# A change to a kernel

A Trainium2 kernel in raw Bass for eight cores. Each change is traced through the code before it is run; then its result is given, and at the end why.

## The inputs

From the reference program:

~~~python
kernel_name = 'mk_seq_preln_d1_jaxref_1024_75665b'
def setup_inputs(seed: int = 0):
    np.random.seed(seed)
    _w = jnp.asarray
    def _L0_attn_setup():
        import jax, jax.numpy as jnp
        import numpy as np
        HEADS = 16
        NUM_CHUNKS = 8
        key = jax.random.key(seed)
        ks = jax.random.split(key, 6)
        B, T, C = (4, 4096, 1024)
        s = 1.0 / np.sqrt(C)
        x = jax.random.normal(ks[0], (B, T, C), jnp.float32)
        Wqkv = jax.random.normal(ks[1], (3 * C, C), jnp.float32) * s
        Wout = jax.random.normal(ks[2], (C, C), jnp.float32) * s
        bout = jnp.zeros((C,), jnp.float32)
        Wl1 = jax.random.normal(ks[3], (64, 1), jnp.float32)
        bl1 = jnp.zeros((64,), jnp.float32)
        Wl2 = jax.random.normal(ks[4], (HEADS, 64), jnp.float32) * 0.125
        bl2 = jnp.zeros((HEADS,), jnp.float32)
        return dict(x=x, Wqkv=Wqkv, Wout=Wout, bout=bout, Wl1=Wl1, bl1=bl1, Wl2=Wl2, bl2=bl2)
    _L0_attn_in = _L0_attn_setup()
    def _L0_ffn_setup():
        import jax, jax.numpy as jnp
        import numpy as np
        HIDDEN_SIZE = 1024
        NUM_EXPERTS = 8
        MOE_INTERMEDIATE_SIZE = 1408
        NUM_EXPERTS_PER_TOK = 2
        SHARED_EXPERT_INTERMEDIATE_SIZE = 2816
        B, T = (2, 1024)
        W_SCALE = 0.02
        key = jax.random.key(seed)
        ks = jax.random.split(key, 8)
        H, E, I, SI = (HIDDEN_SIZE, NUM_EXPERTS, MOE_INTERMEDIATE_SIZE, SHARED_EXPERT_INTERMEDIATE_SIZE)
        return {'x': jax.random.normal(ks[0], (B, T, H), jnp.float32), 'gate_w': jax.random.normal(ks[1], (E, H), jnp.float32) * W_SCALE, 'experts_gate_up': jax.random.normal(ks[2], (E, 2 * I, H), jnp.float32) * W_SCALE, 'experts_down': jax.random.normal(ks[3], (E, H, I), jnp.float32) * W_SCALE, 'shared_gate_w': jax.random.normal(ks[4], (SI, H), jnp.float32) * W_SCALE, 'shared_up_w': jax.random.normal(ks[5], (SI, H), jnp.float32) * W_SCALE, 'shared_down_w': jax.random.normal(ks[6], (H, SI), jnp.float32) * W_SCALE, 'shared_expert_gate_w': jax.random.normal(ks[7], (1, H), jnp.float32) * W_SCALE}
    _L0_ffn_in = _L0_ffn_setup()
    _d = {
        "L0_attn_x": _L0_attn_in["x"],
        "L0_attn_Wqkv": _L0_attn_in["Wqkv"],
        "L0_attn_Wout": _L0_attn_in["Wout"],
        "L0_attn_bout": _L0_attn_in["bout"],
        "L0_attn_Wl1": _L0_attn_in["Wl1"],
        "L0_attn_bl1": _L0_attn_in["bl1"],
        "L0_attn_Wl2": _L0_attn_in["Wl2"],
        "L0_attn_bl2": _L0_attn_in["bl2"],
        "L0_ffn_gate_w": _L0_ffn_in["gate_w"],
        "L0_ffn_experts_gate_up": _L0_ffn_in["experts_gate_up"],
        "L0_ffn_experts_down": _L0_ffn_in["experts_down"],
        "L0_ffn_shared_gate_w": _L0_ffn_in["shared_gate_w"],
        "L0_ffn_shared_up_w": _L0_ffn_in["shared_up_w"],
        "L0_ffn_shared_down_w": _L0_ffn_in["shared_down_w"],
        "L0_ffn_shared_expert_gate_w": _L0_ffn_in["shared_expert_gate_w"],
    }
    _x0 = _d["L0_attn_x"]
    _d["L0_attn_x"] = jax.random.normal(jax.random.fold_in(jax.random.key(seed), 1), (8, 2048, 1024), dtype=_x0.dtype)
    del _x0
    return _d
~~~

## The kernel

This version passes the check below. Parts that the changes do not touch are left out, as marked.

~~~python
import contextlib
import numpy as np
import concourse.bass as bass
import concourse.mybir as mybir
from concourse.bass_utils import run_bass_kernel_spmd
F32 = mybir.dt.float32
BF16 = mybir.dt.bfloat16
I32 = mybir.dt.int32
U32 = mybir.dt.uint32
AF = mybir.ActivationFunctionType
ALU = mybir.AluOpType
AX = mybir.AxisListType
T = 2048
C = 1024
KC = 8
NT = 16
NP = 8
NG = 32
E = 8
I_MOE = 1408
# ... lines 21 to 27 stand in the diff
ROW = sum(NPIECE)
NW = 768
OOB = 4095
CORDER = (1, 6, 2, 5, 3, 4)
B_HI = 0
B_XL = 0
B_XN = 6144
B_WQK = 8192
B_V = 24576
B_LO = 33792
B_WOUT = B_LO
# ... lines 39 to 46 left out
B_WV = B_XNT2 + 8192
# ... lines 48 to 55 left out
K_BI = 23
K_LE = 62
# ... lines 58 to 64 stand in the diff
    d_wqk = nc.dram_tensor("wqk", [128, 16384], F32, kind="ExternalInput")
    d_wv = nc.dram_tensor("wv", [128, 8192], F32, kind="ExternalInput")
    d_wout = nc.dram_tensor("wout", [128, 8192], F32, kind="ExternalInput")
    d_ffnw = [nc.dram_tensor(f"ffnw{q}", [NW, NPIECE[q]], F32, kind="ExternalInput")
              for q in range(3)]
    d_edw = nc.dram_tensor("edw", [256, ROW], F32, kind="ExternalInput")
    d_shw = nc.dram_tensor("shw", [256, ROW], F32, kind="ExternalInput")
    d_gw = nc.dram_tensor("gw", [128, KC * NE], F32, kind="ExternalInput")
    d_bout = nc.dram_tensor("boutp", [128, C], F32, kind="ExternalInput")
    d_idn = nc.dram_tensor("idn", [128, 128], F32, kind="ExternalInput")
    d_onesf = nc.dram_tensor("onesf", [128, 128], F32, kind="ExternalInput")
    d_ups = nc.dram_tensor("ups", [128, 128], F32, kind="ExternalInput")
    d_wl1t = nc.dram_tensor("wl1t", [1, 64], F32, kind="ExternalInput")
# ... lines 78 to 90 stand in the diff
    IDB = nc.alloc_sbuf_tensor("idb", [128, 128], BF16)
    UPS = nc.alloc_sbuf_tensor("upss", [128, 128], BF16)
    GW = nc.alloc_sbuf_tensor("gwsb", [128, KC * NE], F32)
    LGA = nc.alloc_sbuf_tensor("lga", [128, NT * NE], F32)
# ... lines 95 to 104 left out
    PB = [nc.alloc_psum_tensor(f"pb{i}", [128, 512], F32) for i in range(8)]
    def bfv(off, n, p=128):
        return BIG[0:p, off:off + n]
    def f32v(off, nf, p=128):
        return BIG[0:p, off:off + 2 * nf].bitcast(F32)
    WQK = bfv(B_WQK, 16384)
    WV = bfv(B_WV, 8192)
    WOUT = bfv(B_WOUT, 8192)
# ... lines 113 to 128 left out
    WS = bfv(0, B_XNT2)
    HI = B_HI
    LO = B_LO
    LOGP = f32v(B_XN2, 2048, 1)
    H1 = f32v(B_XN2 + 4096, 2048, 65)
    def sc(off, n, p=128):
        return BIG[0:p, B_SCR + off:B_SCR + off + n]
    def scf(off, nf, p=128):
        return BIG[0:p, B_SCR + off:B_SCR + off + 2 * nf].bitcast(F32)
# ... lines 138 to 140 left out
    f0 = 13312
    CST = scf(f0, N_CST)
# ... lines 143 to 148 left out
    TE = scf(f0, NBLK * 8)
# ... lines 150 to 154 left out
    MX1, MX2, TM, SGT, RC16, SM16, PO1, PO2 = V16
# ... lines 156 to 159 left out
    NEX, NB, CB, ST8 = V8
    EB = scf(f0, NBLK + 1)
    f0 += 80
    DE = scf(f0, NBLK + 1)
    f0 += 80
    WUP = sc(f0, 80).bitcast(U32)
    f0 += 80
    WDN = sc(f0, 80).bitcast(U32)
# ... lines 168 to 183 stand in the diff
    b1, b2, b3 = [B_XNT2 + i * 4096 for i in (1, 2, 3)]
    XG = [bfv(b1, 1024), bfv(b1 + 1024, 1024)] + [sc(i * 1024, 1024) for i in range(4)]
    XTB = [bfv(b1 + 2048, 1024), bfv(b1 + 3072, 1024)]
# ... lines 187 to 192 stand in the diff
        return ap.rearrange("p (t e) -> p t e", e=e)
    LG3 = v3(LGA[:], NE)
    KDE = CST[:, K_DE:K_DE + 8]
    K128 = CST[:, K_K128:K_K128 + 15]
    KBI = CST[:, K_BI:K_BI + NBLK]
    KLE = v3(CST[:, K_LE:K_LE + 64])
# ... lines 199 to 206 stand in the diff
    assert len(ORDER) == NBLK
    def slot(b):
        return ORDER[b][0]
    def nth(b):
        return ORDER[b][1]
    def blk(b):
        return nth(b) if slot(b) == 0 else NBLK - 1 - nth(b)
    def after(b):
        rest = [j for j in range(b + 1, NBLK) if slot(j) == slot(b)]
        return rest[0] if rest else None
# ... lines 217 to 222 stand in the diff
        return tg * 22 + i
    def sh_base(i):
        return (HI, i) if i < 11 else (LO, i - 11)
    SLICES = [(k, q, c0, c1) for k in range(6) for q, c0, c1 in (
# ... lines 227 to 246 left out
    QC = ((0, 4), (4, 4), (8, 3))
# ... lines 248 to 250 left out
    SCHED = [("ls", 0), ("ls", 1), ("ln", 0), ("lx", 0), ("ls", 2), ("ln", 1), ("lx", 1),
             ("ls", 3), ("ln", 2), ("lx", 2), ("ln", 3), ("lx", 3), ("lam", 0)]
# ... lines 253 to 303 left out
    for kind, lo, hi in (("lx", 0, NT), ("ln", 0, NT), ("ls", 0, NT)):
# ... lines 305 to 309 left out
    for tg in range(4):
        for i in range(22):
# ... lines 312 to 314 left out
            if i == 1 and tg:
                SCHED.append(("sd", tg - 1))
            if tg == 0:
                SCHED += late.get(i, [])
            for at, item in (((0, 8), "soft"), ((0, 12), "top2"), ((1, 4), "ranks"),
# ... lines 320 to 325 stand in the diff
    assert [it[1:] for it in SCHED if it[0] == "fx"] == [
        (t_, hf) for t_ in range(NT) for hf in (0, 1)]
    a_uses, t7_uses = [], []
    for it in SCHED:
        k_ = it[0]
# ... lines 331 to 348 left out
    def o_bank(it):
        return PB[a_of[it] % 2] if it[1] < 12 else PB[4 + it[2]]
    def s_bank(u, hp):
        return PB[3 + (2 * u + hp) % 3]
# ... lines 353 to 366 stand in the diff
        S = {nm: stack.enter_context(nc.semaphore(nm)) for nm in names}
        block = stack.enter_context(nc.Block())
        @block.sync
        def _(eng):
            def load_xl(t):
                if t >= 7:
                    eng.wait_ge(S["ln1"], t - 2)
                eng.dma_start(XL[(t - 4) % 3], d_x[t * 128:(t + 1) * 128, :]
                              ).then_inc(S["sXL%d" % ((t - 4) % 3)], 16)
# ... lines 376 to 383 left out
            def store_x2(t):
                eng.wait_ge(S["x2"], 2 * t + 2)
                eng.dma_start(d_out[t * 128:(t + 1) * 128, :], XR[t % 4]
# ... lines 387 to 389 left out
                              ).then_inc(S["sX%d" % t], 16)
# ... lines 391 to 409 stand in the diff
                elif it[0] == "l2n" and it[1] + 4 < NT:
                    load_xr(it[1] + 4)
            eng.wait_ge(S["sg"], 1)
            eng.wait_ge(S["att"], NG)
# ... lines 414 to 423 stand in the diff
            eng.dma_start(WQK[:, 0:2048], d_wqk[:, 0:2048]).then_inc(S["sQK0"], 16)
            eng.dma_start(WQK[:, 2048:4096], d_wqk[:, 2048:4096]).then_inc(S["sQK1"], 16)
# ... lines 426 to 435 stand in the diff
                k, q, c0, c1 = SLICES[i]
# ... lines 437 to 446 stand in the diff
                eng.wait_ge(S["ke" if which else "qe"], g + 1)
# ... lines 448 to 450 left out
                eng.tensor_tensor(SQ[i % 4], x, x, ALU.mult).then_inc(S["sq"], 1)
            def bound(g):
                eng.wait_ge(S["bm"], 2 * g + 2)
                if g >= 2:
                    eng.wait_ge(S["negb"], g - 1)
# ... lines 456 to 465 stand in the diff
                eng.tensor_tensor(XR[t % 4], XR[t % 4], BOUT, ALU.add
                                  ).then_inc(S["xrb"], 1)
            conv = 0
            for it in SCHED:
# ... lines 470 to 475 left out
                elif it[0] == "step":
                    g = it[1]
                    if 7 <= g < 11:
# ... lines 479 to 501 stand in the diff
                    t = it[1]
# ... lines 503 to 515 left out
                elif it[0] == "sc":
                    tg, i = it[1:]
# ... lines 518 to 564 stand in the diff
                o = (LO if slot(b) else HI) + (0, P1, P2)[q]
                eng.indirect_dma_start(
                    WS[:, o:o + NPIECE[q]], None, d_wb[q][:],
                    bass.IndirectOffsetOnAxis(ap=col, axis=0),
                    bounds_check=last_row, oob_is_err=False
                ).then_inc(S["sW%s%d" % ("abc"[q], slot(b))], 16)
            def scatter(b):
                eng.wait_ge(S["rye"], 2 * b + 2)
                if b:
                    eng.wait_ge(S["sSA"], 16 * b)
# ... lines 575 to 598 stand in the diff
                eng.wait_ge(S["ru"], 3 * b + 1)
# ... lines 600 to 607 left out
                if b:
                    eng.wait_ge(S["rd"], 2 * b)
# ... lines 610 to 615 stand in the diff
            scatter(NBLK - 1)
            eng.wait_ge(S["sSA"], 16 * NBLK)
        @block.tensor
        def _(eng):
            def mm(out, lhsT, rhs, start, stop):
                return eng.matmul(out, lhsT, rhs, start=start, stop=stop,
                                  skip_group_check=True)
# ... lines 623 to 632 left out
            def lam(part):
                if part == 1:
                    eng.wait_ge(S["sLM"], 48)
# ... lines 636 to 646 left out
            def q_or_k(which, g):
                s_, p = g // 8, g % 8
                b = bank_a(("qk"[which], g))
# ... lines 650 to 656 stand in the diff
                           XNT[s_ % 2][:, kc * 512:(kc + 1) * 512], kc == 0, kc == KC - 1)
                m.then_inc(S["kmm" if which else "qmm"], 1)
            def bound(which, g):
# ... lines 660 to 663 left out
                if i == 0:
                    eng.wait_ge(S["sW"], 16)
                mm(PB[2][:], ONESF[:], SQ[i % 4], True, True).then_inc(S["bmm"], 1)
# ... lines 667 to 709 left out
            def v_unit(s_, j):
# ... lines 711 to 717 stand in the diff
                    m = mm(b[:], XNT[s_ % 2][:, x0:x0 + 128], WV[:, o:o + 512],
                           kc == 0, kc == KC - 1)
                m.then_inc(S["vmm"], 1)
            def out_proj(t_, hf):
# ... lines 722 to 724 left out
                else:
                    b = o_bank(("o", t_, hf))
                    if t_ == 12:
                        eng.wait_ge(S["exp"], 4 * NG)
# ... lines 729 to 735 stand in the diff
                           WOUT[:, o:o + 512], kc == 0, kc == KC - 1)
                m.then_inc(S["omm"], 1)
            def s_chunk(tg, i):
                c = i_c(tg, i)
                base, j = sh_base(i)
# ... lines 741 to 747 stand in the diff
                    eng.wait_ge(S["qe"], NG)
# ... lines 749 to 754 left out
                m.then_inc(S["sg"], 1)
# ... lines 756 to 760 left out
                for kc in range(KC):
                    o = base + gu_off(j, kc, 1)
                    m = mm(PB[2 + c % 2][:], WS[:, o:o + 128],
                           XNT2[tg][:, kc * 512:(kc + 1) * 512], kc == 0, kc == KC - 1)
# ... lines 765 to 777 stand in the diff
                    t, hf = j // 2, j % 2
                    if i >= 4:
                        eng.wait_ge(S["sde"], i - 3)
# ... lines 781 to 787 left out
            def ranks():
                eng.wait_ge(S["rsel"], 1)
                eng.wait_ge(S["sde"], 8)
                eng.wait_ge(S["sUP"], 16)
                mm(PB[4][:, 0:128], UPS[:], SELT, True, False)
                for s_ in range(1, 16):
                    n = (16 - s_) * 8
                    mm(PB[4][:, s_ * 8:128], ONESF[:], SELT[:, 0:n], False, s_ == 15)
                for t in range(16):
# ... lines 797 to 806 stand in the diff
                    t_ = it[1]
                    o = bank_7(it)[:].bitcast(BF16)
                    if t_ == 0:
                        eng.wait_ge(S["sID"], 16)
# ... lines 811 to 831 left out
                elif k_ == "fx":
# ... lines 833 to 837 left out
                    for i in range(4):
                        c0 = (hf * 4 + i) * 128
# ... lines 840 to 856 left out
            def t_bank(use):
                i = t_of[use]
                if i >= 2:
                    nm, val = t_done(t_uses[i - 2])
                    eng.wait_ge(S[nm], val)
                else:
                    eng.wait_ge(S["sde"], 32)
# ... lines 864 to 871 left out
            def h_t(b, q):
                o = t_bank(("h", b, q))
                eng.wait_ge(S["rh"], 3 * b + q + 1)
                c0, nq = QC[q]
# ... lines 876 to 879 left out
            def gate_up(b, q):
                k = 3 * b + q
                w = QC[q][1] * 128
                base = LO if slot(b) else HI
# ... lines 884 to 890 stand in the diff
                    eng.wait_ge(S["rh"], k - 1)
# ... lines 892 to 895 left out
                for up, bank_ in ((0, gb), (1, ub)):
                    for kc in range(KC):
                        o = base + gu_off(4 * q, kc, up)
                        m = mm(bank_[:, 0:w], xt[:, kc * 128:(kc + 1) * 128],
                               WS[:, o:o + w], kc == 0, kc == KC - 1)
# ... lines 901 to 907 stand in the diff
                        eng.wait_ge(S["rye"], 2 * b - 1 + hf)
                    else:
                        eng.wait_ge(S["sde"], 32)
# ... lines 911 to 931 left out
        def _(eng):
# ... lines 933 to 942 left out
            def lam_a(part):
# ... lines 944 to 946 left out
                elif part == 1:
                    eng.wait_ge(S["sLM"], 48)
# ... lines 949 to 952 left out
                else:
                    eng.wait_ge(S["l2"], 1)
                    act(LCOL[:], PB[3][:, 0:256], AF.Exp, scale=-1.0).then_inc(S["lexp"], 1)
            for it in SCHED:
# ... lines 957 to 1022 left out
                elif k_ == "soft":
                    eng.wait_ge(S["ge"], NT)
                    eng.wait_ge(S["rd1"], 1)
                    act(SGT, LG3[:, :, 8], AF.Exp, scale=-1.0).then_inc(S["rsg"], 1)
                    act(EX, T1, AF.Exp).then_inc(S["rex"], 1)
                elif k_ == "sc":
                    c = i_c(*it[1:])
                    eng.wait_ge(S["sg"], c + 1)
                    if c >= 2:
                        eng.wait_ge(S["sh"], c - 1)
                    act(SGB[c % 2], PB[c % 2][:], AF.Silu).then_inc(S["ssil"], 1)
# ... lines 1034 to 1056 left out
        def _(eng):
            def tt_(out, a, b, op):
                return eng.tensor_tensor(out, a, b, op)
            def ts1(out, a, s, op):
                return eng.tensor_single_scalar(out, a, s, op)
            def red(out, a, op):
                return eng.tensor_reduce(out, a, AX.X, op)
            def over_t(a):
                return a.unsqueeze(1).broadcast_to((128, 16, 8))
# ... lines 1066 to 1079 left out
            SC3, T13, OH13, OH23, POS3, EX3 = [
                v3(a) for a in (SC, T1, OH1, OH2, POS, EX)]
            def top2():
                eng.wait_ge(S["rsg"], 1)
# ... lines 1084 to 1086 left out
                eng.wait_ge(S["rex"], 1)
# ... lines 1088 to 1115 left out
                tt_(SELT, OH1, OH2, ALU.add).then_inc(S["rsel"], 1)
            def places():
                eng.wait_ge(S["rrk"], 1)
# ... lines 1119 to 1135 left out
                tt_(CB, CB, ST8, ALU.subtract)
                eng.drain()
                tt_(CB, CB, KG39, ALU.add)
# ... lines 1139 to 1162 stand in the diff
                eng.drain()
                red(EB[:, 0:n], v3(TE), ALU.add)
                eng.drain()
                ts1(EB[:, 0:n], EB[:, 0:n], 7.0, ALU.min)
# ... lines 1167 to 1176 left out
                eng.drain().then_inc(S["rtab"], 1)
            def s_sum(i):
# ... lines 1179 to 1182 left out
                ts1(xa_of(t)[:, hf * 512:(hf + 1) * 512], PB[4 + i % 4][:],
                    SGT[:, t:t + 1], ALU.mult).then_inc(S["sde"], 1)
            for it in SCHED:
                k_ = it[0]
                if k_ == "lam":
                    if it[1] == 0:
                        eng.wait_ge(S["iota"], 1)
                        ts1(LOGP, LOGP, 1.0, ALU.add).then_inc(S["ip1"], 1)
# ... lines 1191 to 1220 left out
                elif k_ == "k":
# ... lines 1222 to 1226 left out
                    eng.tensor_copy(KR[g % 3], PB[a_of[it] % 2][:]).then_inc(S["ke"], 1)
# ... lines 1228 to 1237 left out
                elif k_ == "av":
# ... lines 1239 to 1247 left out
                    tt_(ATN[g % 2][:, c * 256:(c + 1) * 256].rearrange(
                            "p (a d) -> p a d", d=64),
                        ps[:, :, 0:64], RC[:].unsqueeze(2).broadcast_to((128, 4, 64)),
                        ALU.mult).then_inc(S["atn"], 1)
# ... lines 1252 to 1269 left out
                elif k_ == "o":
# ... lines 1271 to 1274 left out
                    tt_(x, o_bank(it)[:], x, ALU.add).then_inc(S["x2"], 1)
# ... lines 1276 to 1281 left out
                elif k_ == "soft":
                    eng.wait_ge(S["ge"], NT)
                    eng.wait_ge(S["sCN"], 32)
                    red(MX1, LG3[:, :, 0:8], ALU.max)
                    eng.drain()
                    tt_(T13, LG3[:, :, 0:8], over_e(MX1), ALU.subtract).then_inc(S["rd1"], 1)
                elif k_ == "top2":
# ... lines 1289 to 1294 stand in the diff
                    c = i_c(*it[1:])
# ... lines 1296 to 1304 left out
            def h_evict(b, q):
                c0, nq = QC[q]
# ... lines 1307 to 1312 left out
            def h_mul(b, q):
                k = 3 * b + q
                c0, nq = QC[q]
# ... lines 1316 to 1318 left out
                    eng.wait_ge(S["ht"], k - 2)
# ... lines 1320 to 1326 stand in the diff
                        eng.wait_ge(S["sSA"], 16 * (b - 3))
# ... lines 1328 to 1335 stand in the diff
                    h_evict(b - 1, 2)
# ... lines 1337 to 1354 left out
def prep_in_maps(inputs):
# ... lines 1356 to 1369 left out
    for hf in (0, 1):
        cols = slice(hf * I_MOE, (hf + 1) * I_MOE)
# ... lines 1372 to 1374 left out
    for e in range(E + 2):
# ... lines 1376 to 1378 left out
        rowsw[e * 128:(e + 1) * 128] = np.concatenate(parts + [_chunked_fm(dnt[e])], axis=1)
    cst = np.zeros((128, N_CST), np.float32)
    cst[:, K_DE:K_DE + 8] = 8 - np.arange(8)
    cst[:, K_K128:K_K128 + 15] = 128 * np.arange(1, 16)
# ... lines 1383 to 1395 stand in the diff
        ffnw1=np.ascontiguousarray(rowsw[128:896, P1:P2]),
        ffnw2=np.ascontiguousarray(rowsw[128:896, P2:ROW]),
        edw=np.concatenate([rowsw[0:128], rowsw[896:1024]], axis=0),
        shw=np.ascontiguousarray(rowsw[1024:]),
        gw=_chunked_fm(np.concatenate([g["L0_ffn_gate_w"],
                                       g["L0_ffn_shared_expert_gate_w"].reshape(1, C)],
                                      axis=0).T),
        boutp=np.ascontiguousarray(np.broadcast_to(g["L0_attn_bout"], (128, C))),
        idn=np.eye(128, dtype=np.float32),
        onesf=np.ones((128, 128), np.float32),
        ups=np.triu(np.ones((128, 128), np.float32), 1),
# ... lines 1407 to 1413 stand in the diff
    return o[0:T]
# ... lines 1415 to 1420 left out
    return np.stack(outs, axis=0).astype(np.float32)
~~~

## The check

Each version is built for the chip and then run in the instruction-level simulator with its race detector on. The run must end, and the outputs must be finite and agree with the reference within bounds. A version can fail by a data race, a semaphore race, a deadlock, NaN or inf, wrong values, a read of memory that it has not written, or a refusal by the build. The simulator fills memory that was never written with NaN and refuses most reads of bytes that still belong to an earlier tile.

## Change 1, to the kernel above

~~~diff
--- before.py
+++ after.py
@@ -21,7 +21,7 @@
 NE = 9
 NCORE = 8
 NBLK = 39
-SPL = 20
+SPL = 21
 NPIECE = (8192, 14336, 11264)
 P1 = NPIECE[0]
 P2 = NPIECE[0] + NPIECE[1]
@@ -58,7 +58,9 @@
 K_ROWM = 126
 K_GE = 127
 K_G39 = 135
-N_CST = 144
+K_NT = 143
+K_PT = 144
+N_CST = 146
 def build_nc():
     nc = bass.Bass("TRN2", target_bir_lowering=False)
     d_x = nc.dram_tensor("x", [T, C], F32, kind="ExternalInput")
@@ -78,13 +80,13 @@
     d_bl1 = nc.dram_tensor("bl1c", [64, 1], F32, kind="ExternalInput")
     d_wl2t = nc.dram_tensor("wl2t", [65, 16], F32, kind="ExternalInput")
     d_cst = nc.dram_tensor("cst", [128, N_CST], F32, kind="ExternalInput")
-    d_rows = nc.dram_tensor("rows0", [128, 64], I32, kind="ExternalInput")
-    d_tab0 = nc.dram_tensor("tab0", [NBLK * 128, 2], I32, kind="ExternalInput")
+    d_rows = nc.dram_tensor("rows0", [128, 16], I32, kind="ExternalInput")
+    d_iota = nc.dram_tensor("iota0", [128, 128], F32, kind="ExternalInput")
+    d_val = nc.dram_tensor("val0", [128, 192], F32, kind="ExternalInput")
     d_zero = nc.dram_tensor("zrows", [128, C], F32, kind="ExternalInput")
     d_out = nc.dram_tensor("out", [T + 128, C], F32, kind="ExternalOutput")
     d_wb = [nc.dram_tensor(f"wb{q}", [NW, NPIECE[q]], BF16) for q in range(2)] + [d_ffnw[2]]
     d_xn = nc.dram_tensor("xnd", [T + 128, C], BF16)
-    d_tab = nc.dram_tensor("tabd", [NBLK * 128, 2], I32)
     BIG = nc.alloc_sbuf_tensor("big", [128, B_END], BF16)
     IDN32 = nc.alloc_sbuf_tensor("idn32", [128, 128], F32)
     ONESF = nc.alloc_sbuf_tensor("onesf_sb", [128, 128], BF16)
@@ -168,16 +170,23 @@
     f0 += 80
     TE2 = scf(f0, NBLK + 1)
     f0 += 80
-    PIDX = sc(f0, 64).bitcast(U32)
+    ROWSU = sc(f0, 32).bitcast(U32)
+    ROWSI = sc(f0, 32).bitcast(I32)
+    f0 += 32
+    BLS = scf(f0, 32)
     f0 += 64
-    ROWSI = sc(f0, 128).bitcast(I32)
-    ROWSF = sc(f0, 128).bitcast(F32)
-    ROWSU = sc(f0, 128).bitcast(U32)
+    SLS = scf(f0, 32)
+    f0 += 64
+    W32 = scf(f0, 32)
+    f0 += 64
+    VAL = sc(f0, 192)
+    f0 += 192
+    IOB = sc(f0, 128)
     f0 += 128
-    IXW = sc(f0, 4 * NBLK)
-    IXI = IXW.bitcast(U32)
-    IXF = IXW.bitcast(F32)
-    f0 += 4 * NBLK
+    IXU = sc(f0, 80).bitcast(U32)
+    f0 += 80
+    IXW = scf(f0, NBLK + 1)
+    f0 += 80
     SELT = sc(f0, 128)
     f0 += 128
     assert B_SCR + f0 <= B_END, (B_SCR + f0, B_END)
@@ -187,6 +196,9 @@
     HB = bfv(b2, I_MOE)
     HTB = bfv(b2 + 2048, I_MOE)
     YB = [f32v(b3, 1024), f32v(b3 + 2048, 1024), scf(4096, 1024), scf(6144, 1024)]
+    OHS = [bfv(b1 + i * 1664, 512) for i in (0, 1)]
+    OHB = [bfv(b1 + i * 1664 + 512, 4 * NBLK) for i in (0, 1)]
+    TBR = [bfv(b1 + i * 1664 + 704, 24 * NBLK) for i in (0, 1)]
     def xa_of(t):
         return XA[t % 2] if t < 14 else YB[t - 14]
     def v3(ap, e=8):
@@ -199,8 +211,10 @@
     KROWM = CST[:, K_ROWM:K_ROWM + 1]
     KGE = CST[:, K_GE:K_GE + 8]
     KG39 = CST[:, K_G39:K_G39 + 8]
+    KNT = CST[:, K_NT:K_NT + 1]
+    KPT = CST[:, K_PT:K_PT + 1]
     ORDER = [(0, 0), (0, 1), (0, 2)]
-    for k in range(SPL - 1):
+    for k in range(NBLK - SPL):
         ORDER.append((1, k))
         if k + 3 < SPL:
             ORDER.append((0, k + 3))
@@ -217,6 +231,11 @@
     def may_need(b):
         j = blk(b)
         return range(1, min(j, 6) + 1) if slot(b) == 0 else range(max(1, j - 31), 7)
+    def cols(c0, c1):
+        n = -(-(c1 - c0) // 4096)
+        w = (c1 - c0) // n
+        return [(c0 + i * w, c0 + (i + 1) * w if i < n - 1 else c1) for i in range(n)]
+    NPC = [len(cols(0, n)) for n in NPIECE]
     def xl_of(t):
         return XR[t] if t < 4 else XL[(t - 4) % 3]
     def i_c(tg, i):
@@ -320,6 +339,12 @@
                              ((1, 6), "places"), ((1, 10), "steps")):
                 if (tg, i) == at:
                     SCHED.append((item,))
+            if tg == 2 and 4 <= i < 12:
+                SCHED.append(("tb", i - 4))
+            if tg == 2 and 5 <= i < 13:
+                SCHED.append(("tm", i - 5))
+            if (tg, i) == (2, 14):
+                SCHED.append(("tf",))
     SCHED.append(("sd", 3))
     for kind in ("l2", "l2n", "g"):
         assert [it[1] for it in SCHED if it[0] == kind] == list(range(NT)), kind
@@ -353,14 +378,14 @@
     names = ("sIN", "sQK0", "sQK1", "sQK2", "sQK3", "sWV", "sWO", "sW", "sPA",
              "sPB", "sPC", "sLA", "sLB", "sLC", "sXL0", "sXL1", "sXL2", "sX0", "sX1", "sX2", "sX3",
              "sXR0", "sXR1", "sXR2", "sXR3", "sS20", "sS21", "sS22", "sS23", "sBO", "sXN0", "sXN1", "sZ", "sZP",
-             "sCN", "sTS", "sIX", "sG0", "sG1", "sG2", "sG3", "sG4", "sG5", "sID", "sUP", "sLM", "sWa0", "sWa1", "sWb0", "sWb1",
+             "sCN", "sCB", "sG0", "sG1", "sG2", "sG3", "sG4", "sG5", "sID", "sUP", "sLM", "sWa0", "sWa1", "sWb0", "sWb1",
              "sWc0", "sWc1", "sSA", "sSH0", "sSH1",
              "sCV0", "sCV1", "sCV2", "sCV3", "sCV4", "sCV5",
              "iota", "ip1", "logp", "l1", "rel", "hone", "l2", "lexp", "lcol",
              "ls", "ln1", "lx", "lxe", "qmm", "qe", "kmm", "ke", "sq", "bmm", "bm", "prd",
              "negb", "st", "exp", "av", "atn", "atm", "att", "vmm", "ve", "omm", "x2", "xrb",
              "l2s", "ln2", "fx", "fxe", "gmm", "ge", "xc",
-             "rd1", "rex", "rsg", "rsel", "rrk", "rpos", "rtab",
+             "rd1", "rex", "rsg", "rsel", "rrk", "rpos", "rtab", "tbd", "tm", "tf",
              "sg", "su", "ssil", "sh", "sd", "sde",
              "xt", "xte", "rg", "ru", "rsil", "rh", "ht", "hte", "rd", "rye")
     with contextlib.ExitStack() as stack:
@@ -391,19 +416,17 @@
             for (dst, src) in ((WL1T[:], d_wl1t[:]), (BL1[:], d_bl1[:]),
                                (WL2T[:], d_wl2t[:])):
                 eng.dma_start(dst, src).then_inc(S["sLM"], 16)
+            for t in (4, 5, 6):
+                load_xl(t)
             for (dst, src) in ((IDN32[:], d_idn[:]), (GW[:], d_gw[:])):
                 eng.dma_start(dst, src).then_inc(S["sIN"], 16)
             for it in SCHED:
-                if it[0] == "ln" and it[1] == 1:
-                    for t in (4, 5, 6):
-                        load_xl(t)
-                elif it[0] == "ln" and 4 <= it[1] < NT - 3:
+                if it[0] == "ln" and 4 <= it[1] < NT - 3:
                     load_xl(it[1] + 3)
                 elif it[0] == "step" and it[1] == 5:
                     eng.dma_start(BOUT, d_bout[:]).then_inc(S["sBO"], 16)
                     for t in range(4):
                         load_xr(t)
-                    eng.dma_start(d_tab[:], d_tab0[:]).then_inc(S["sZ"], 16)
                     eng.dma_start(d_out[T:T + 128, :], d_zero[:]).then_inc(S["sZ"], 16)
                 elif it[0] == "o" and it[2] == 1:
                     store_x2(it[1])
@@ -414,10 +437,6 @@
             eng.wait_ge(S["lxe"], NT)
             eng.dma_start(CST, d_cst[:]).then_inc(S["sCN"], 16)
             eng.dma_start(ROWSI, d_rows[:]).then_inc(S["sCN"], 16)
-            eng.wait_ge(S["sTS"], 512)
-            eng.dma_start(IXW.bitcast(I32).rearrange("p (b k) -> p b k", k=2),
-                          d_tab[:].rearrange("(b p) k -> p b k", p=128)
-                          ).then_inc(S["sIX"], 16)
         @block.gpsimd
         def _(eng):
             eng.dma_start(IDB[:], d_idn[:]).then_inc(S["sID"], 16)
@@ -426,10 +445,13 @@
             eng.dma_start(ONESF[:], d_onesf[:]).then_inc(S["sW"], 16)
             eng.iota(LOGP, [[1, T]], channel_multiplier=0,
                      allow_small_or_imprecise_dtypes=True).then_inc(S["iota"], 1)
-            eng.dma_start(WV, d_wv[:]).then_inc(S["sWV"], 16)
+            for c0, c1 in cols(0, 8192):
+                eng.dma_start(WV[:, c0:c1], d_wv[:, c0:c1]).then_inc(S["sWV"], 16)
             eng.dma_start(WQK[:, 4096:8192], d_wqk[:, 4096:8192]).then_inc(S["sQK2"], 16)
-            eng.dma_start(WQK[:, 8192:16384], d_wqk[:, 8192:16384]).then_inc(S["sQK3"], 16)
-            eng.dma_start(WOUT, d_wout[:]).then_inc(S["sWO"], 16)
+            for c0, c1 in cols(8192, 16384):
+                eng.dma_start(WQK[:, c0:c1], d_wqk[:, c0:c1]).then_inc(S["sQK3"], 16)
+            for c0, c1 in cols(0, 8192):
+                eng.dma_start(WOUT[:, c0:c1], d_wout[:, c0:c1]).then_inc(S["sWO"], 16)
             eng.dma_start(UPS[:], d_ups[:]).then_inc(S["sUP"], 16)
             eng.dma_start(d_xn[T:T + 128, :], d_zero[:]).then_inc(S["sZP"], 16)
             def convert(i):
@@ -437,10 +459,13 @@
                 rows = slice((CORDER[k] - 1) * 128, CORDER[k] * 128)
                 eng.dma_start(d_wb[q][rows, c0:c1], d_ffnw[q][rows, c0:c1]
                               ).then_inc(S["sCV%d" % k], 16)
+            def load_w(o, src, c0, c1, sem):
+                for a, b in cols(c0, c1):
+                    eng.dma_start(bfv(o + a, b - a), src[:, a:b]).then_inc(S[sem], 16)
             def add_shared(t):
                 eng.wait_ge(S["sde"], 2 * t + 2)
                 eng.indirect_dma_start(
-                    d_out[:], bass.IndirectOffsetOnAxis(ap=ROWSU[:, 4 * t:4 * t + 1], axis=0),
+                    d_out[:], bass.IndirectOffsetOnAxis(ap=ROWSU[:, t:t + 1], axis=0),
                     xa_of(t), None, compute_op=ALU.add).then_inc(S["sSH%d" % (t % 2)], 16)
             def square(which, g):
                 i = 2 * g + which
@@ -456,10 +481,10 @@
                 eng.tensor_tensor(PRD[g % 2][:], MXB[g % 2][:, 0:2], MXB[g % 2][:, 2:4],
                                   ALU.mult).then_inc(S["prd"], 1)
             def gather(b):
-                k = 2 * blk(b)
+                k = blk(b)
                 eng.indirect_dma_start(
                     XG[b % 6], None, d_xn[:],
-                    bass.IndirectOffsetOnAxis(ap=IXI[:, k:k + 1], axis=0)
+                    bass.IndirectOffsetOnAxis(ap=IXU[:, k:k + 1], axis=0)
                 ).then_inc(S["sG%d" % (b % 6)], 16)
             def add_bout(t):
                 eng.wait_ge(S["sXR%d" % (t % 4)], 16 * (t // 4 + 1))
@@ -479,23 +504,20 @@
                         if g == 7:
                             eng.wait_ge(S["sBO"], 16)
                         add_bout(g - 7)
-                    if 2 <= g < 26:
+                    if 8 <= g < 32 and g % 2 == 0:
                         eng.wait_ge(S["st"], 2 * (g - 1))
                         convert(conv)
                         conv += 1
                     if g == 24:
                         eng.wait_ge(S["ln1"], NT)
                         eng.wait_ge(S["lx"], NT)
-                        eng.dma_start(bfv(B_HI, P1), d_shw[0:128, 0:P1]
-                                      ).then_inc(S["sPA"], 16)
+                        load_w(HI, d_shw[0:128, :], 0, P1, "sPA")
                     if g == 32:
                         eng.wait_ge(S["kmm"], NG)
-                        eng.dma_start(bfv(B_HI + P1, P2 - P1), d_shw[0:128, P1:P2]
-                                      ).then_inc(S["sPB"], 16)
+                        load_w(HI, d_shw[0:128, :], P1, P2, "sPB")
                     if g == 34:
                         eng.wait_ge(S["av"], 64)
-                        eng.dma_start(bfv(B_HI + P2, ROW - P2), d_shw[0:128, P2:ROW]
-                                      ).then_inc(S["sPC"], 16)
+                        load_w(HI, d_shw[0:128, :], P2, ROW, "sPC")
                 elif it[0] == "o" and it[2] == 1 and 4 <= it[1] + 2 < NT:
                     add_bout(it[1] + 2)
                 elif it[0] == "l2n":
@@ -518,47 +540,40 @@
                     c = i_c(tg, i)
                     if c == 3:
                         eng.wait_ge(S["omm"], 32)
-                        eng.dma_start(bfv(B_LO, P1), d_shw[128:256, 0:P1]
-                                      ).then_inc(S["sLA"], 16)
+                        load_w(LO, d_shw[128:256, :], 0, P1, "sLA")
                     if c == 5:
                         eng.wait_ge(S["ln2"], NT)
                         for k in range(4):
                             eng.wait_ge(S["sS2%d" % k], 64)
-                        eng.dma_start(bfv(B_LO + P1, P2 - P1), d_shw[128:256, P1:P2]
-                                      ).then_inc(S["sLB"], 16)
+                        load_w(LO, d_shw[128:256, :], P1, P2, "sLB")
                     if c == 7:
                         eng.wait_ge(S["ge"], NT)
                         eng.wait_ge(S["xc"], NT)
                         eng.wait_ge(S["sXN0"], 128)
                         eng.wait_ge(S["sXN1"], 128)
-                        eng.dma_start(bfv(B_LO + P2, ROW - P2), d_shw[128:256, P2:ROW]
-                                      ).then_inc(S["sLC"], 16)
-                    if i in ((12, 15, 18), (2, 5, 8, 11, 14), (2, 5, 8, 11), ())[tg]:
+                        load_w(LO, d_shw[128:256, :], P2, ROW, "sLC")
+                    if i in ((12, 14, 16, 18, 20), tuple(range(2, 20, 2)), tuple(range(2, 20, 2)), (2,))[tg]:
                         eng.wait_ge(S["sg"], c - 1)
                         convert(conv)
                         conv += 1
+                    if c == 10:
+                        eng.wait_ge(S["sg"], 8)
+                        eng.dma_start(IOB, d_iota[:]).then_inc(S["sCB"], 16)
+                        eng.dma_start(VAL, d_val[:]).then_inc(S["sCB"], 16)
                     if c == 77:
                         eng.wait_ge(S["su"], 77)
-                        eng.dma_start(WS[:, HI:HI + P1], d_edw[0:128, 0:P1]
-                                      ).then_inc(S["sWa0"], 16)
-                        eng.dma_start(WS[:, HI + P1:HI + P2], d_edw[0:128, P1:P2]
-                                      ).then_inc(S["sWb0"], 16)
-                        eng.wait_ge(S["sIX"], 16)
+                        load_w(HI, d_edw[0:128, :], 0, P1, "sWa0")
+                        load_w(HI, d_edw[0:128, :], P1, P2, "sWb0")
+                        eng.wait_ge(S["tf"], 1)
                         eng.wait_ge(S["sZP"], 16)
                         gather(0)
                         gather(1)
                 elif it[0] == "sd" and it[1] < 3:
                     if it[1] == 0:
                         eng.wait_ge(S["sCN"], 32)
+                        eng.wait_ge(S["sZ"], 16)
                     for t in range(4):
                         add_shared(4 * it[1] + t)
-                elif it[0] == "places":
-                    eng.wait_ge(S["rpos"], 1)
-                    eng.wait_ge(S["sZ"], 32)
-                    for j in range(32):
-                        eng.indirect_dma_start(
-                            d_tab[:], bass.IndirectOffsetOnAxis(ap=PIDX[:, j:j + 1], axis=0),
-                            ROWSI[:, 2 * j:2 * j + 2], None).then_inc(S["sTS"], 16)
             last_row = eng.to_reg(NW - 1)
             def weights(b, q):
                 col = WDN[:, blk(b):blk(b) + 1] if slot(b) else WUP[:, blk(b) - 1:blk(b)]
@@ -575,24 +590,18 @@
                 else:
                     eng.wait_ge(S["sSH0"], 128)
                     eng.wait_ge(S["sSH1"], 128)
-                k = 2 * blk(b)
+                k = blk(b)
                 eng.indirect_dma_start(
-                    d_out[:], bass.IndirectOffsetOnAxis(ap=IXI[:, k:k + 1], axis=0),
+                    d_out[:], bass.IndirectOffsetOnAxis(ap=IXU[:, k:k + 1], axis=0),
                     YB[b % 4], None, compute_op=ALU.add).then_inc(S["sSA"], 16)
             eng.wait_ge(S["su"], 88)
-            eng.dma_start(WS[:, LO:LO + P1], d_edw[128:256, 0:P1]).then_inc(S["sWa1"], 16)
-            for t in (12, 13):
+            load_w(LO, d_edw[128:256, :], 0, P1, "sWa1")
+            load_w(LO, d_edw[128:256, :], P1, P2, "sWb1")
+            for t in range(12, 16):
                 add_shared(t)
-            eng.dma_start(WS[:, LO + P1:LO + P2], d_edw[128:256, P1:P2]
-                          ).then_inc(S["sWb1"], 16)
-            for t in (14, 15):
-                add_shared(t)
-            eng.dma_start(WS[:, HI + P2:HI + ROW], d_edw[0:128, P2:ROW]
-                          ).then_inc(S["sWc0"], 16)
+            load_w(HI, d_edw[0:128, :], P2, ROW, "sWc0")
             for b in range(2, 5):
                 gather(b)
-            eng.dma_start(WS[:, LO + P2:LO + ROW], d_edw[128:256, P2:ROW]
-                          ).then_inc(S["sWc1"], 16)
             eng.wait_ge(S["rtab"], 1)
             for b in range(NBLK):
                 nb = after(b)
@@ -610,6 +619,8 @@
                     if after(b - 1):
                         weights(after(b - 1), 2)
                     scatter(b - 1)
+                if b == 2:
+                    load_w(LO, d_edw[128:256, :], P2, ROW, "sWc1")
                 if nb:
                     eng.wait_ge(S["ru"], 3 * b + 3)
                     weights(nb, 1)
@@ -650,7 +661,8 @@
                 if which == 0:
                     eng.wait_ge(S["lxe"], 4 * s_ + 4)
                     if s_ == 0:
-                        eng.wait_ge(S["sQK%d" % (0, 1, 2, 2, 3, 3, 3, 3)[p]], 16)
+                        k_ = (0, 1, 2, 2, 3, 3, 3, 3)[p]
+                        eng.wait_ge(S["sQK%d" % k_], 32 if k_ == 3 else 16)
                 for kc in range(KC):
                     o = p * 2048 + which * 1024 + kc * 128
                     m = mm(b[:], WQK[:, o:o + 128],
@@ -711,7 +723,7 @@
                 t, hf = j // 2, j % 2
                 b = bank_a(("v", s_, j))
                 eng.wait_ge(S["lxe"], 4 * s_ + t + 1)
-                eng.wait_ge(S["sWV"], 16)
+                eng.wait_ge(S["sWV"], 32)
                 for kc in range(KC):
                     o = kc * 1024 + hf * 512
                     x0 = kc * 512 + t * 128
@@ -729,7 +741,7 @@
                     else:
                         eng.wait_ge(S["x2"], 2 * t_ + hf - 1)
                 eng.wait_ge(S["att"], 8 * (s_ + 1))
-                eng.wait_ge(S["sWO"], 16)
+                eng.wait_ge(S["sWO"], 32)
                 for kc in range(KC):
                     o = kc * 1024 + hf * 512
                     m = mm(b[:], ATT[(8 * s_ + kc) % 16][:, t * 128:(t + 1) * 128],
@@ -741,7 +753,8 @@
                 if i == 0:
                     eng.wait_ge(S["xc"], 4 * tg + 4)
                 if tg == 0 and i in (0, 4, 11, 15):
-                    eng.wait_ge(S[{0: "sPA", 4: "sPB", 11: "sLA", 15: "sLB"}[i]], 16)
+                    eng.wait_ge(S[{0: "sPA", 4: "sPB", 11: "sLA", 15: "sLB"}[i]],
+                                16 * NPC[i % 11 // 4])
                 if c >= 2:
                     eng.wait_ge(S["ssil"], c - 1)
                 else:
@@ -765,13 +778,15 @@
                 m.then_inc(S["su"], 1)
             def s_down(tg):
                 if tg == 0:
-                    eng.wait_ge(S["sPC"], 16)
-                    eng.wait_ge(S["sLC"], 16)
+                    eng.wait_ge(S["sPC"], 16 * NPC[2])
+                    eng.wait_ge(S["sLC"], 16 * NPC[2])
                     eng.wait_ge(S["x2"], 32)
                     eng.wait_ge(S["atn"], 2 * NG)
                     eng.wait_ge(S["ge"], NT)
                 elif tg == 1:
                     eng.wait_ge(S["rpos"], 1)
+                elif tg == 2:
+                    eng.wait_ge(S["tf"], 1)
                 eng.wait_ge(S["sh"], 22 * tg + 22)
                 for j in range(8):
                     i = tg * 8 + j
@@ -797,10 +812,21 @@
                     m = mm(PB[4][:, 128:136], ONESF[:], SELT[:, t * 8:(t + 1) * 8],
                            t == 0, t == 15)
                 m.then_inc(S["rrk"], 1)
+            def table(n):
+                eng.wait_ge(S["tbd"], n + 1)
+                if n == 0:
+                    eng.wait_ge(S["sde"], 16)
+                for i in range(4):
+                    m = mm(PB[4][:, 0:6 * NBLK], OHS[n % 2][:, i * 128:(i + 1) * 128],
+                           TBR[n % 2][:, i * 6 * NBLK:(i + 1) * 6 * NBLK],
+                           n + i == 0, n == 7 and i == 3)
+                m.then_inc(S["tm"], 1)
             for it in SCHED:
                 k_ = it[0]
                 if k_ == "lam":
                     lam(it[1])
+                elif k_ == "tm":
+                    table(it[1])
                 elif k_ == "at":
                     turn(it[1])
                 elif k_ == "lx":
@@ -884,7 +910,7 @@
                 if q == 0:
                     eng.wait_ge(S["xte"], b + 1)
                 if q < 2:
-                    eng.wait_ge(S["sW%s%d" % ("ab"[q], slot(b))], 16 * (nth(b) + 1))
+                    eng.wait_ge(S["sW%s%d" % ("ab"[q], slot(b))], 16 * (nth(b) + NPC[q]))
                 gb, ub = (PB[0], PB[1]) if k % 2 == 0 else (PB[2], PB[3])
                 if k >= 2:
                     eng.wait_ge(S["rsil"], k - 1)
@@ -901,7 +927,7 @@
                     m.then_inc(S["ru" if up else "rg"], 1)
             def down(b):
                 base = LO if slot(b) else HI
-                eng.wait_ge(S["sWc%d" % slot(b)], 16 * (nth(b) + 1))
+                eng.wait_ge(S["sWc%d" % slot(b)], 16 * (nth(b) + NPC[2]))
                 eng.wait_ge(S["hte"], 3 * b + 3)
                 for hf in (0, 1):
                     if b:
@@ -1139,24 +1165,71 @@
                 eng.drain()
                 tt_(ST8, CB, NB, ALU.subtract)
                 eng.drain()
-                ts1(NEX, ST8, 128.0, ALU.mult)
-                eng.drain()
-                tt_(POS3, v3(PB[4][:, 0:128]), over_t(NEX), ALU.add)
-                eng.drain()
-                tt_(T13, OH13, POS3, ALU.mult)
-                eng.drain()
-                red(PO1, T13, ALU.add)
-                tt_(OH13, OH23, POS3, ALU.mult)
-                eng.drain()
-                red(PO2, OH13, ALU.add)
-                eng.drain()
-                pix = PIDX.rearrange("p (t k) -> p t k", k=2)
-                eng.tensor_copy(pix[:, :, 0], PO1)
-                eng.tensor_copy(pix[:, :, 1], PO2)
-                rw = ROWSF.rearrange("p (t k c) -> p t k c", k=2, c=2)
-                eng.tensor_copy(rw[:, :, 0, 1], MX1)
-                eng.tensor_copy(rw[:, :, 1, 1], MX2)
+                rank = v3(PB[4][:, 0:128])
+                bls, sls, w32, val = [
+                    a_.rearrange("p (t k) -> p t k", k=2) if a_ is not VAL else
+                    a_.rearrange("p (j v) -> p j v", v=6) for a_ in (BLS, SLS, W32, VAL)]
+                cm = TE[:, 0:240].rearrange("p (t j) -> p t j", j=15)
+                for k, oh in ((0, OH13), (1, OH23)):
+                    tt_(T13, oh, rank, ALU.mult)
+                    tt_(POS3, oh, over_t(ST8), ALU.mult)
+                    eng.drain()
+                    red(PO1, T13, ALU.add)
+                    red(PO2, POS3, ALU.add)
+                    eng.drain()
+                    tt_(cm, K128.unsqueeze(1).broadcast_to((128, 16, 15)),
+                        PO1.unsqueeze(2).broadcast_to((128, 16, 15)), ALU.is_le)
+                    eng.drain()
+                    red(TM, cm, ALU.add)
+                    eng.drain()
+                    tt_(bls[:, :, k], PO2, TM, ALU.add)
+                    eng.scalar_tensor_tensor(sls[:, :, k], TM, -128.0, PO1,
+                                             ALU.mult, ALU.add)
+                    eng.tensor_copy(w32[:, :, k], MX1 if k == 0 else MX2)
+                    eng.drain()
+                eng.wait_ge(S["sCB"], 32)
+                for v_ in (2, 3, 4):
+                    eng.tensor_copy(val[:, :, v_], W32)
+                    eng.drain()
+                    if v_ < 4:
+                        tt_(W32, W32, val[:, :, v_], ALU.subtract)
+                        eng.drain()
                 eng.drain().then_inc(S["rpos"], 1)
+            def table(n):
+                if n >= 2:
+                    eng.wait_ge(S["tm"], n - 1)
+                j = slice(4 * n, 4 * n + 4)
+                ohs = OHS[n % 2].rearrange("p (j s) -> p j s", s=128)
+                ohb = OHB[n % 2].rearrange("p (j b) -> p j b", b=NBLK)
+                tt_(ohb, KBI.unsqueeze(1).broadcast_to((128, 4, NBLK)),
+                    BLS[:, j].unsqueeze(2).broadcast_to((128, 4, NBLK)), ALU.is_equal)
+                tt_(ohs, IOB.unsqueeze(1).broadcast_to((128, 4, 128)),
+                    SLS[:, j].unsqueeze(2).broadcast_to((128, 4, 128)), ALU.is_equal)
+                eng.drain()
+                val = VAL.rearrange("p (j v) -> p j v", v=6)
+                for i in range(4):
+                    m = tt_(TBR[n % 2][:, i * 6 * NBLK:(i + 1) * 6 * NBLK].rearrange(
+                                "p (v b) -> p v b", b=NBLK),
+                            ohb[:, i, :].unsqueeze(1).broadcast_to((128, 6, NBLK)),
+                            val[:, 4 * n + i, :].unsqueeze(2).broadcast_to((128, 6, NBLK)),
+                            ALU.mult)
+                eng.drain().then_inc(S["tbd"], 1)
+            def slots():
+                n = NBLK
+                eng.wait_ge(S["tm"], 8)
+                eng.tensor_copy(TE[:, 0:6 * n], PB[4][:, 0:6 * n])
+                eng.drain()
+                eng.scalar_tensor_tensor(TE2[:, 0:n], TE[:, n:2 * n], 128.0, TE[:, 0:n],
+                                         ALU.mult, ALU.add)
+                eng.tensor_scalar(DE[:, 0:n], TE[:, 5 * n:6 * n], KNT, KPT,
+                                  ALU.mult, ALU.add)
+                tt_(IXW[:, 0:n], TE[:, 2 * n:3 * n], TE[:, 3 * n:4 * n], ALU.add)
+                eng.drain()
+                tt_(TE2[:, 0:n], TE2[:, 0:n], DE[:, 0:n], ALU.add)
+                tt_(IXW[:, 0:n], IXW[:, 0:n], TE[:, 4 * n:5 * n], ALU.add)
+                eng.drain()
+                eng.tensor_copy(IXU[:, 0:n], TE2[:, 0:n])
+                eng.drain().then_inc(S["tf"], 1)
             def steps():
                 n = NBLK
                 tt_(v3(TE), over_b(CB), over_be(KBI), ALU.is_le)
@@ -1289,6 +1362,10 @@
                     top2()
                 elif k_ == "places":
                     places()
+                elif k_ == "tb":
+                    table(it[1])
+                elif k_ == "tf":
+                    slots()
                 elif k_ == "steps":
                     steps()
                 elif k_ == "sc":
@@ -1320,7 +1397,7 @@
                 tt_(HB[:, c0 * 128:(c0 + nq) * 128], SGB[k % 2][:, 0:nq * 128],
                     PB[1 + 2 * (k % 2)][:, 0:nq * 128], ALU.mult).then_inc(S["rh"], 1)
             def y_evict(b):
-                k = 2 * blk(b) + 1
+                k = blk(b)
                 for hf in (0, 1):
                     eng.wait_ge(S["rd"], 2 * b + hf + 1)
                     if b >= 4:
@@ -1328,8 +1405,7 @@
                     elif b < 2:
                         eng.wait_ge(S["sSH%d" % b], 128)
                     ts1(YB[b % 4][:, hf * 512:(hf + 1) * 512], PB[6 + hf][:],
-                        IXF[:, k:k + 1], ALU.mult).then_inc(S["rye"], 1)
-            eng.wait_ge(S["sIX"], 16)
+                        IXW[:, k:k + 1], ALU.mult).then_inc(S["rye"], 1)
             for b in range(NBLK):
                 h_mul(b, 0)
                 if b:
@@ -1383,13 +1459,15 @@
     cst[:, K_BI:K_BI + NBLK] = np.arange(NBLK)
     cst[:, K_LE:K_LE + 64] = np.tril(np.ones((8, 8))).reshape(1, 64)
     cst[:, K_ROWM] = np.arange(128) - 128 - OOB
+    cst[:, K_NT] = -(T + np.arange(128))
+    cst[:, K_PT] = T + np.arange(128)
     cst[:, K_GE:K_GE + 8] = np.arange(8) >= 3
     cst[:, K_G39:K_G39 + 8] = NBLK * (np.arange(8) >= 3)
-    tok = np.arange(T, dtype=np.int32).reshape(16, 128).T
-    rows0 = np.zeros((128, 16, 2, 2), np.int32)
-    rows0[:, :, :, 0] = tok[:, :, None]
-    tab0 = np.zeros((NBLK * 128, 2), np.int32)
-    tab0[:, 0] = T + np.arange(NBLK * 128) % 128
+    rows0 = np.ascontiguousarray(np.arange(T, dtype=np.int32).reshape(16, 128).T)
+    val0 = np.zeros((128, 16, 2, 6), np.float32)
+    val0[:, :, :, 0] = np.arange(128)[:, None, None]
+    val0[:, :, :, 1] = np.arange(16)[None, :, None]
+    val0[:, :, :, 5] = 1.0
     shared = dict(
         wqk=wqk, wv=_chunked_fm(wqkv[2 * C:3 * C].T), wout=_chunked_fm(g["L0_attn_Wout"].T),
         ffnw0=np.ascontiguousarray(rowsw[128:896, 0:P1]),
@@ -1407,7 +1485,8 @@
         wl1t=np.ascontiguousarray(g["L0_attn_Wl1"].T),
         bl1c=np.ascontiguousarray(g["L0_attn_bl1"].reshape(64, 1)),
         wl2t=np.concatenate([g["L0_attn_Wl2"].T, g["L0_attn_bl2"].reshape(1, 16)], axis=0),
-        cst=cst, rows0=rows0.reshape(128, 64), tab0=tab0,
+        cst=cst, rows0=rows0, val0=val0.reshape(128, 192),
+        iota0=np.ascontiguousarray(np.broadcast_to(np.arange(128, dtype=np.float32), (128, 128))),
         zrows=np.zeros((128, C), np.float32))
     return [dict(shared, x=np.ascontiguousarray(x[b])) for b in range(NCORE)]
 def unpack_out(o):
~~~

### Trace

1. Hunks in order.
   - SPL goes from 20 to 21. CST gains two columns. `d_tab`/`d_tab0` go; `d_iota` and `d_val` arrive; `d_rows` becomes [128,16].
   - Scratch: PIDX and the old IXW go. BLS, SLS, W32, VAL, IOB, IXU and a new IXW arrive.
   - OHS/OHB/TBR alias `b1`. ORDER loops over `NBLK - SPL`. `cols` and `NPC` are new.
   - SCHED gains tb/tm/tf. The names lose sTS and sIX, and gain sCB, tbd, tm, tf.
   - Sync: XL loads move earlier, one sZ DMA goes, the table readback goes.
   - GpSimd: loads are split, converts are rescheduled, VAL and IOB loads are added, the table scatter is removed, and the sWc1 load moves into the loop.
   - Tensor: wait counts change, `table` uses PB[4], and `s_down(2)` waits tf.
   - Vector: `places` is rewritten; `table` and `slots` are new; `y_evict` reads the new IXW. Host arrays match.

2. SPL. The loop has k = 0..17. With the three leading entries this gives 3+18+18 = 39, as the assert wants. Slot 0 holds blocks 0..20 and slot 1 holds 38 down to 21. Could slot 0 need expert 7, or slot 1 expert 0, neither of which is in `d_ffnw`? An expert holds at most 2048 tokens, so 16 blocks. Expert 0 ends by block 15 and expert 7, packed to the end, starts no lower than 23. Closed.

3. Scratch. Removed: 64+128+156 = 348 elements. Added: 32+64+64+64+192+128+80+80 = 704. Growth is 356 bf16, plus four for CST if its step follows N_CST, guarded by `assert B_SCR + f0 <= B_END`. B_END and the CST step stand in left-out lines.

4. Split loads. `cols` gives 2 pieces for 8192, 4×3584 for 14336, and 3 for 11264 (3754, 3754, 3756). NPC = (2,4,3). WV and WO wait 32; sQK3 waits 32. `NPC[i % 11 // 4]` gives index 0,1,0,1 for i = 0,4,11,15. `16 * (nth(b) + NPC[q])` is 32 for the first block of sWa0, 48 for the next; each refill is one DMA. Every wait is the full sum of its increments, which the Trainium skill's DMA page requires ("only the full 16 means all data landed"). Since refills follow `ru`/`rd`, no later DMA can fill an earlier wait.

5. sWc1 now issues at b = 2, after `scatter(1)`. The first slot-1 block is b = 3 (ORDER[3] = (1,0)), whose `down` waits 48. GpSimd at b = 2 needs rd 4 and rye 4, which come from blocks 0 and 1, so no cycle. Old LO down weights were last read by `s_down(3)`; `add_shared(15)` waited sde 32. The first slot-1 q=2 refill comes at b = 4, after rd 8. Closed.

6. Converts. Before: 24 + 3+5+4 = 36. After: even g from 8 to 30 is 12, and 5+9+9+1 = 24, so 36 again, the same SLICES in order. The last is at tg 3, i 2.

7. XL 4..6 have no wait and target fresh memory 0..6144, while WQK starts at 8192. Later loads still run for ln 4..12. sZ now gets one DMA, and the wait is 16, moved before the first `add_shared`.

8. VAL and IOB are written by GpSimd DMA at c = 10, so the F32 to BF16 cast is on the engine that supports it. By then the queue has passed omm 32, sS2, ln2, ge, xc and sXN, so attention-phase users of that scratch are finished. Vector waits sCB 32 before touching val columns 2..4; IOB is under the same wait.

9. `places`. For each k, PO1 is the rank and PO2 the start block; `K128 <= PO1` counts floor(rank/128). cm takes 240 of TE's 312 columns. bls = start + floor, sls = remainder, equal to the old position rank + 128·ST8 split in two. Is every dependent pair separated? A drain sits between each write and its reader, including W32 and val. OH13 is no longer overwritten. One PSUM operand per instruction keeps the two-PSUM-input rule. PB[4] is free for `s_down(1)` only after rpos, which is incremented at the end.

10. `table`. Per buffer: 512 + 156 ≤ 704, and 704 + 936 = 1640 ≤ 1664; two buffers reach 3328 of b1's 4096. Who still reads b1? `b1` is XNT2[1], read by tg 1's chunks through su 44. Vector reaches tb 0 at tg 2, i 4, after sc items whose product consumes up matmuls of c ≥ 44; its exact wait is left out, but it consumes PB results of tensor-ordered matmuls. Later, `gather(0)` writes XG[0] in b1 after tf, which follows tm 8.
    - Ring: tb 0 and tb 1 run free, tb 2 waits tm 1, tb 7 waits tm 6. tm n waits tbd n+1. tm n-2 stands at i = n+3, before tb n at i = n+4, so no cycle.

11. PB[4] as accumulator: `start` holds only at n+i = 0, `stop` at n=7, i=3, 234 columns in one bank. Could anything else write the bank meanwhile? `s_down(1)` precedes, and sde 16 is awaited, so its evictions are over. The chunks use PB[0..3]. `s_down(2)` waits tf. By the PSUM page of the Trainium skill, `first_mm` clears the whole bank's bits, so a stray start would matter; none falls in this window.

12. Values. A slot matches at most one token, so columns hold p, t, three bf16 parts of the weight, and a count. p ≤ 127 and t ≤ 15 are exact in bf16. Index = 128t + p + count·(−(T+p)) + T+p: the token when filled, T+p when empty, distinct across partitions. Weight is the sum of three parts, zero if empty. KNT and KPT share F32, so the two pointer scalars are legal. TE, TE2 and DE were last used by `steps` at (1,10), earlier on the same queue. tf follows a drain after IXU.

13. Consumers. Gathers wait tf; scatters follow later on that queue. `y_evict` reads IXW on Vector itself after drains. ROWSU column t holds 128t + p. The removed sIX and sTS waits belonged only to the DRAM table.

14. No fault was found. The riskiest new access is TBR in b1, between XNT2[1] reads and the gathers, closed by the tensor chunk order before and `eng.wait_ge(S["tf"], 1)` after. Next is PB[4], closed by `S["sde"], 16` and tf. Left over are the unseen space constants. The forecast is a pass.

Verdict before the run: it passes the check (chance of passing: 82 in 100).

### Result

The version passed the check. It also gave the right result on a Trainium2 chip.

## Why change 1 passed

A near version read memory that it had not written, or went out of bounds:

~~~text
RuntimeError: Attempt to read data for sbuf tensor big (id: 6) accessed memory that's partially uninitialized
~~~

From that version to this one:

~~~diff
--- before.py
+++ after.py
@@ -235,5 +235,5 @@
         n = -(-(c1 - c0) // 4096)
         w = (c1 - c0) // n
-        return [(c0 + i * w, c0 + (i + 1) * w) for i in range(n)]
+        return [(c0 + i * w, c0 + (i + 1) * w if i < n - 1 else c1) for i in range(n)]
     NPC = [len(cols(0, n)) for n in NPIECE]
     def xl_of(t):
~~~

The place that breaks most easily is the splitting of the loads. For the down piece, `ROW - P2` is 11264, so `cols` gives n = 3 and w = 3754, and 3 × 3754 = 11262. The line `c0 + (i + 1) * w if i < n - 1 else c1` makes the last part 3756 wide, and the piece is covered. 8192 (2 × 4096) and 14336 (4 × 3584) divide exactly.

The near version lacks that condition. Each `load_w(..., P2, ROW, ...)` then leaves the last two columns of its slot unwritten, while the semaphores still reach 16 × 3, so every wait passes. Matmuls that read the down weights can meet bytes that no DMA wrote. The message says this of `big`, "partially uninitialized". It names no instruction. A shared-expert down matmul is likely, since `sPC` and `sLC` load first.

The rule comes from the code and the message: a semaphore count shows that DMAs ended, not that they covered the tile.

The new table holds too. `s_down(1)` waits `rpos`, `table(0)` waits `sde` 16 and `s_down(2)` waits `tf`, so no other group opens in PB[4] meanwhile. In `table`, `slots` and the printed lines of `places` a drain stands between dependent Vector instructions.

The trace in hindsight. Step 4 decided it: it lists the parts of 11264 as "3754, 3754, 3756", which sum to 11264, although it does not say what the shorter last part would leave unwritten, and step 14 ranks other accesses as riskier. Recounted: 348 removed, 704 added, 356 growth; 36 converts both ways; 1640 of 1664 and 3328 of 4096; 234 columns in PB[4]. Step 3 left the space limit to constants not printed, and step 10 the exact Vector wait before `tb` 0; step 2's packing of experts also rests partly on left-out lines. The run settles space and, for these inputs, the values and the order of b1.

To carry over. When one load is cut into equal parts by integer division, multiply the parts back and compare with the width for every size used, here 8192, 14336 and 11264; full semaphore counts do not show that the tail was written.
